# A change to a kernel

A Trainium2 kernel in Tile for eight cores. Each change is traced through the code before it is run; then its result is given, and at the end why.

## The inputs

From the reference program:

~~~python
kernel_name = 'mk_adj_preln_d1_adj_r2_5d7581'
_drawn_inputs = setup_float32
def setup_float32(seed: int=0):
    np.random.seed(seed)
    _w = jnp.asarray
    def _rec_inputs():
        import jax
        import jax.numpy as jnp
        _gk = jax.random.key(0)
        x = 7.22e-05 + 1 * jax.random.normal(jax.random.fold_in(_gk, 1), (64, 128, 512), jnp.float32)
        _a = jax.random.bernoulli(jax.random.fold_in(_gk, 2), 0.03125, (128, 128))
        _a = jnp.logical_or(_a, jnp.swapaxes(_a, -1, -2))
        _a = jnp.logical_or(_a, jnp.eye(128, dtype=bool))
        _af = _a.astype(jnp.float32)
        _af = _af * jax.random.uniform(jax.random.fold_in(_gk, 3), (128, 128), jnp.float32, 0.05, 0.108252)
        adj = _af
        return (x, adj)
    x, adj = _rec_inputs()
    def _L0_gnn_setup():
        import jax, jax.numpy as jnp
        import numpy as np
        def _ada_gcn(xn, weight, bias):
            N, B, L = xn.shape
            x_norm = xn / jnp.maximum(jnp.linalg.norm(xn, axis=-1, keepdims=True), 1e-12)
            mean_sim = jnp.einsum('nbl,mbl->nm', x_norm, x_norm) / B
            k = max(int(N * 0.3), 1)
            _, idx = jax.lax.top_k(mean_sim, k + 1)
            rows = jnp.arange(N)[:, None]
            non_self = idx != rows
            order = jnp.cumsum(non_self.astype(jnp.int32), axis=1) - 1
            keep = non_self & (order < k)
            mask = jnp.zeros((N, N), dtype=bool).at[jnp.broadcast_to(rows, idx.shape), idx].set(keep)
            A = jnp.where(mask, mean_sim, jnp.zeros((), mean_sim.dtype))
            deg = A.sum(axis=0)
            dinv = jnp.where(deg > 0, jax.lax.rsqrt(deg), jnp.zeros((), deg.dtype))
            An = dinv[:, None] * A * dinv[None, :]
            xw = jnp.einsum('nbl,lo->nbo', xn, weight)
            out = jnp.einsum('sd,sbl->dbl', An, xw) + bias
            return out
        key = jax.random.key(0)
        k1, k2 = jax.random.split(key)
        B, L, N = (32, 128, 512)
        x = jax.random.normal(k1, (B, L, N), dtype=jnp.float32)
        limit = float(np.sqrt(6.0 / (L + L)))
        weight = jax.random.uniform(k2, (L, L), dtype=jnp.float32, minval=-limit, maxval=limit)
        bias = jnp.zeros((L,), dtype=jnp.float32)
        return {'x': x, 'weight': weight, 'bias': bias}
    _L0_gnn_all = _L0_gnn_setup()
    _L0_gnn_in = {k: v for k, v in _L0_gnn_all.items() if k in ('bias',)}
    del _L0_gnn_all
    return {'x': x, 'adj': adj, 'L0_gnn_bias': _L0_gnn_in['bias']}
def setup_float32(seed=0):
    import zlib
    import numpy as np
    out = dict(_drawn_inputs(seed))
    spreads = {'L0_gnn_bias': (0.0, 0.1)}
    factors = {}
    for name, (base, spread) in spreads.items():
        noise = np.random.default_rng([zlib.crc32(name.encode()), seed]).standard_normal(out[name].shape)
        drawn = base * np.exp(spread * noise) if base else spread * noise
        out[name] = jnp.asarray(drawn.astype(out[name].dtype))
    for name, factor in factors.items():
        out[name] = (out[name] * factor).astype(out[name].dtype)
    return out
def setup_inputs():
    return {k: jnp.asarray(v).astype(jnp.bfloat16) for k, v in setup_float32(0).items()}
~~~

## The kernel

This version passes the check below.

~~~python
from concourse import bass, mybir
from concourse.libnrt import PhysicalAddress, get_dma_mask_from_physical, logical_to_physical_core_id
F32 = mybir.dt.float32
BF16 = mybir.dt.bfloat16
F16 = mybir.dt.float16
I32 = mybir.dt.int32
ACT = mybir.ActivationFunctionType
ALU = mybir.AluOpType
ENG = mybir.EngineType
NB = 8
N = 512
KSEL = 153
DIAG = 9.0
DVAL = -0.125
AIM = 145
WIN = 16
WARM0, WARM1, WARM2, WARM3 = 14, 2, 9, 5
WARM4 = 0
XW_EARLY, XW_LATE = 1, 5
SPLIT = 4
PIECES = [(0, 0, 256), (0, 256, N)] + [(b, 0, N) for b in range(1, NB)]
FOUR = {ENG.PE, ENG.DVE, ENG.Activation, ENG.Pool}
CORES = [list(range(8))]
SQ_POOL = (1, 2, 4, 5)
G_ACT = (0, 1, 3, 7)
XN_POOL = (1, 2, 3, 4)
MX_POOL = ()
XN_PSUM = (2, 3, 4, 6)
ORDER = (
    "bn0 ag0 bn1 sd0 nm0 g0 rc0 ag1 bn2 nm1 sd1 g1 bn5 hs0 ag2 hs1 rc1 ag5 g2 sd5 bn3 sq0 sd2 du2 nr0 r21 mx0 ag3 "
    "hs2 rc5 iv0 sq1 rc2 sd3 bn6 bc0 nr1 du2 sc0 mx1 rc3 ag6 nm3 iv1 r22 g5 r25 g3 bc1 xn0 sq2 hs5 g6 sc1 sm0 bn7 "
    "nr2 sd6 xn1 mx2 hs3 ag7 sq5 rc6 iv2 bn4 bc2 sd7 sq3 hs6 xn2 nm7 sm1 nr3 g7 ag4 mx3 g4 sm2 nr5 rc7 sd4 iv3 hs4 "
    "hs7 rc4 bc3 mx5 iv5 sq6 xn3 nr6 sq7 bc5 r24 nr7 mx6 sq4 sc5 sm3 iv6 mx7 iv7 nr4 bc7 xn5 bc6 mx4 sc7 sm5 iv4 "
    "xn6 bc4 xn7 sm6 xn4 sm7 sm4 "
)
def input_shard_spec():
    return {"x": (("core_a", "core_b", "hbm"), None, None)}
def exact_topk(nc, cst, sim, a_own):
    tb = cst.tile([64, 1], I32, name="tb")
    cand = cst.tile([64, 1], I32, name="cand")
    bit = cst.tile([64, 1], I32, name="bit")
    cnt = cst.tile([64, 1], F32, name="xcnt")
    m1 = cst.tile([64, N], F32, name="xm1")
    m2 = cst.tile([64, N], F32, name="xm2")
    zero = cst.tile([64, N], F32, name="xzero")
    nc.vector.memset(zero[:], 0.0)
    nc.vector.memset(tb[:], 0)
    for k in range(30, -1, -1):
        nc.vector.tensor_scalar(out=cand[:], in0=tb[:], scalar1=1 << k, scalar2=None, op0=ALU.bitwise_or)
        nc.vector.tensor_scalar(out=m1[:], in0=sim, scalar1=cand[:].bitcast(F32), scalar2=None, op0=ALU.is_ge, op1=ALU.add, accum_out=cnt[:])
        nc.vector.tensor_scalar(out=bit[:], in0=cnt[:], scalar1=float(KSEL), scalar2=None, op0=ALU.is_ge)
        nc.vector.tensor_scalar(out=bit[:], in0=bit[:], scalar1=k, scalar2=None, op0=ALU.logical_shift_left)
        nc.vector.tensor_tensor(out=tb[:], in0=tb[:], in1=bit[:], op=ALU.bitwise_or)
    t = tb[:].bitcast(F32)
    nc.vector.tensor_scalar(out=m1[:], in0=sim, scalar1=t, scalar2=None, op0=ALU.is_gt, op1=ALU.add, accum_out=cnt[:])
    nc.vector.tensor_scalar(out=cnt[:], in0=cnt[:], scalar1=-1.0, scalar2=float(KSEL), op0=ALU.mult, op1=ALU.add)
    nc.vector.tensor_scalar(out=m2[:], in0=sim, scalar1=t, scalar2=None, op0=ALU.is_equal)
    rk = cst.tile([64, N], F32, name="xrk")
    nc.vector.tensor_tensor_scan(out=rk[:], data0=m2[:], data1=zero[:], initial=0.0, op0=ALU.add, op1=ALU.add)
    nc.vector.scalar_tensor_tensor(out=m2[:], in0=rk[:], scalar=cnt[:], in1=m2[:], op0=ALU.is_le, op1=ALU.mult)
    nc.vector.tensor_tensor(out=m1[:], in0=m1[:], in1=m2[:], op=ALU.add)
    nc.vector.tensor_tensor(out=a_own, in0=m1[:], in1=sim, op=ALU.mult)
def kernel(tc, ins, outs):
    nc = tc.nc
    x, adj, bias = ins["x"], ins["adj"], ins["L0_gnn_bias"]
    out = outs[0]
    pools = [tc.sbuf_pool(name="cst", bufs=1)]
    with pools[0] as cst:
        def sb(shape, dt, name):
            return cst.tile(shape, dt, name=name)
        x_sb = [sb([128, N], BF16, f"x{b}") for b in range(NB)]
        w_sb = sb([128, 128], BF16, "w_sb")
        bias_sb = sb([128, 1], BF16, "bias_sb")
        bias_f = sb([128, 1], F32, "bias_f")
        eps = sb([128, 1], F32, "eps")
        tiny = sb([128, 1], F32, "tiny")
        dumb = sb([128, N], BF16, "dumb")
        ones_h = sb([128, 128], BF16, "ones_h")
        tl = sb([128, 1], F32, "tl")
        ident = sb([128, 128], BF16, "ident")
        nident = sb([128, 128], BF16, "nident")
        ident16 = sb([128, 128], F16, "ident16")
        sel = sb([128, 4, 4, 16], F16, "sel")
        pj = sb([128, 8, 16], F32, "pj")
        selj = sb([128, 16], F32, "selj")
        wm = sb([64, WIN, 2], F32, "wm")
        idx = sb([64, N], I32, "idx")
        g = [sb([128, N], BF16, f"g{b}") for b in range(NB)]
        hsq = [sb([128, N], BF16, f"hsq{b}") for b in range(NB)]
        sc = [sb([128, N], BF16, f"sc{b}") for b in range(NB)]
        xn = [sb([128, N], BF16, f"xn{b}") for b in range(NB)]
        xw = [sb([128, 4, 128], BF16, f"xw{b}") for b in range(NB)]
        wb = [sb([128, 128], BF16, f"wb{b}") for b in range(NB)]
        st = [sb([128, 6], F32, f"st{b}") for b in range(NB)]
        mv = [sb([128, 2], F32, f"mv{b}") for b in range(NB)]
        nm = [sb([128, 1], F32, f"nm{b}") for b in range(NB)]
        sd = [sb([128, 1], F32, f"sd{b}") for b in range(NB)]
        rstd = [sb([128, 1], F32, f"rstd{b}") for b in range(NB)]
        r2 = [sb([128, 1], BF16, f"r2{b}") for b in range(NB)]
        nrm = [sb([128, 4], F32, f"nrm{b}") for b in range(NB)]
        nrc = [sb([128, 4], F32, f"nrc{b}") for b in range(NB)]
        inv = [sb([128, 4], BF16, f"inv{b}") for b in range(NB)]
        simp = sb([128, 4, N], F16, "simp")
        recv = sb([128, 4, N], F16, "recv")
        a_own = sb([64, N], BF16, "a_own")
        a_full = sb([128, 4, N], BF16, "a_full")
        big = sb([128, 7, NB, N], BF16, "big")
        res = [sb([128, N], BF16, f"res{b}") for b in range(NB)]
        for b in range(NB):
            nc.sync.dma_start(out=x_sb[b][:], in_=x[b])
        nc.sync.dma_start(out=w_sb[:], in_=adj[:, :])
        nc.sync.dma_start(out=bias_sb[:], in_=bias[:].unsqueeze(1))
        with tc.psum_pool(name="ps_sim", bufs=1) as ps_sim, tc.psum_pool(name="ps_q", bufs=2) as ps_q, \
                tc.psum_pool(name="ps_b", bufs=2) as ps_b, tc.manual_schedule(engines=FOUR):
            nc.vector.memset(eps[:], 1e-5)
            nc.vector.memset(tiny[:], 1.2e-38)
            nc.scalar.activation(out=tl[:], in_=eps[:], func=ACT.Sqrt)
            nc.vector.memset(dumb[:], 0.0)
            nc.vector.memset(ones_h[:], 1.0)
            nc.gpsimd.memset(pj[:], 1.0 / 64.0)
            nc.gpsimd.affine_select(out=pj[:], in_=pj[:], pattern=[[-16, 8], [-1, 16]], base=0,
                                    channel_multiplier=1, compare_op=ALU.is_equal, fill=0.0)
            nc.gpsimd.affine_select(out=ident[:], in_=ones_h[:], pattern=[[-1, 128]], base=0,
                                    channel_multiplier=1, compare_op=ALU.is_equal, fill=0.0)
            nc.vector.memset(sel[:], 0.0)
            nc.vector.tensor_reduce(out=selj[:], in_=pj[:].rearrange("p r j -> p j r"), axis=mybir.AxisListType.X, op=ALU.add)
            for c in range(4):
                nc.vector.tensor_copy(out=sel[:, c, c, :], in_=selj[:])
            nc.scalar.copy(out=ident16[:], in_=ident[:])
            nc.vector.tensor_scalar(out=nident[:], in0=ident[:], scalar1=-DIAG, scalar2=None, op0=ALU.mult)
            nc.gpsimd.iota(wm[:], pattern=[[2, WIN], [1, 2]], base=N - 2 * (KSEL - 1), channel_multiplier=0, allow_small_or_imprecise_dtypes=True)
            nc.gpsimd.iota(idx[:], pattern=[[-1, N]], base=N - 1, channel_multiplier=0)
            warm = ps_b.tile([128, N], F32, name="bc")
            def dummies(tile, k):
                for _ in range(k):
                    nc.tensor.matmul(tile[:], dumb[:, 0:128], dumb[:], start=True, stop=True)
            dummies(warm, WARM0)
            def xw_mm(pool, name, b):
                xw_ps = pool.tile([128, N], F32, name=name)
                for c in range(4):
                    nc.tensor.matmul(xw_ps[:, c * 128:(c + 1) * 128], g[b][:, c * 128:(c + 1) * 128], wb[b][:], start=True, stop=True)
                nc.scalar.copy(out=xw[b][:], in_=xw_ps[:].rearrange("p (c o) -> p c o", c=4))
            sim_ps = [ps_sim.tile([128, N], F32, name=f"sim{c}") for c in range(4)]
            ssq, bc = {}, {}
            sims = [int(w[2]) for w in ORDER.split() if w[:2] == "sm"]
            for word in ORDER.split():
                kind, b = word[:-1], int(word[-1])
                if kind == "bn":
                    nc.vector.bn_stats(out=st[b][:], in_=x_sb[b][:])
                elif kind == "ag":
                    nc.vector.bn_aggr(out=mv[b][:], in_=st[b][:])
                elif kind == "nm":
                    nc.gpsimd.tensor_scalar(out=nm[b][:], in0=mv[b][:, 0:1], scalar1=-1.0, scalar2=1.0, op0=ALU.mult, op1=ALU.mult)
                elif kind == "sd":
                    nc.scalar.activation(out=sd[b][:], in_=mv[b][:, 1:2], func=ACT.Sqrt, bias=eps[:])
                elif kind == "rc":
                    nc.vector.reciprocal(out=rstd[b][:], in_=sd[b][:])
                elif kind == "g" and b in G_ACT:
                    nc.scalar.activation(out=g[b][:], in_=x_sb[b][:], func=ACT.Relu, bias=nm[b][:])
                elif kind == "g":
                    nc.vector.tensor_scalar(out=g[b][:], in0=x_sb[b][:], scalar1=mv[b][:, 0:1], scalar2=0.0, op0=ALU.subtract, op1=ALU.max)
                elif kind == "r2":
                    nc.gpsimd.tensor_tensor(out=r2[b][:], in0=rstd[b][:], in1=rstd[b][:], op=ALU.mult)
                elif kind == "hs" and b in SQ_POOL:
                    nc.gpsimd.tensor_tensor(out=hsq[b][:], in0=g[b][:], in1=g[b][:], op=ALU.mult)
                elif kind == "hs":
                    nc.scalar.activation(out=hsq[b][:], in_=g[b][:], func=ACT.Square, scale=rstd[b][:])
                elif kind == "sq":
                    ssq[b] = ps_q.tile([128, 4], F32, name="ssq")
                    wcol = r2[b][:] if b in SQ_POOL else ones_h[:, 0:1]
                    for c in range(4):
                        nc.tensor.matmul(ssq[b][:, c:c + 1], hsq[b][:, c * 128:(c + 1) * 128], wcol, start=True, stop=True)
                elif kind == "nr":
                    nc.scalar.activation(out=nrm[b][:], in_=ssq[b][:], func=ACT.Sqrt)
                elif kind == "mx":
                    (nc.gpsimd if b in MX_POOL else nc.vector).tensor_scalar_max(out=nrc[b][:], in0=nrm[b][:], scalar1=1e-12)
                elif kind == "iv":
                    with nc.allow_low_precision(reason="inverse norms feed bf16 products"):
                        nc.vector.reciprocal(out=inv[b][:], in_=nrc[b][:])
                elif kind == "bc":
                    bc[b] = ps_b.tile([128, N], F32, name="bc")
                    for c in range(4):
                        nc.tensor.matmul(bc[b][:, c * 128:(c + 1) * 128], inv[b][:, c:c + 1].to_broadcast([128, 128]), ident[:], start=True, stop=True)
                elif kind == "sc":
                    nc.scalar.activation(out=sc[b][:], in_=bc[b][:], func=ACT.Copy, scale=rstd[b][:])
                elif kind == "xn" and b in XN_PSUM:
                    nc.vector.scalar_tensor_tensor(out=xn[b][:], in0=g[b][:], scalar=rstd[b][:], in1=bc[b][:], op0=ALU.mult, op1=ALU.mult)
                elif kind == "xn":
                    (nc.gpsimd if b in XN_POOL else nc.vector).tensor_tensor(out=xn[b][:], in0=g[b][:], in1=sc[b][:], op=ALU.mult)
                elif kind == "du":
                    dummies(sim_ps[0], b)
                elif kind == "sm" and b != sims[-2]:
                    for c in range(4):
                        w = N - c * 128
                        for bb in (sims[-2:] if b == sims[-1] else [b]):
                            nc.tensor.matmul(sim_ps[c][:, 0:w], xn[bb][:, c * 128:(c + 1) * 128], xn[bb][:, c * 128:],
                                             start=(bb == sims[0]), stop=(bb == sims[-1]))
                        if b == sims[0]:
                            nc.tensor.matmul(sim_ps[c][:, 0:128], ident[:], nident[:], start=False, stop=False)
            def lower(tile, slot, c, n):
                nc.tensor.matmul(tile[:, slot * 128:(slot + 1) * 128], simp[:, c, n * 128:(n + 1) * 128], ident16[:], start=True, stop=True)
            for c in (0, 2):
                nc.scalar.copy(out=simp[:, c, c * 128:], in_=sim_ps[c][:, 0:N - c * 128])
            for c in (1, 3):
                nc.vector.tensor_copy(out=simp[:, c, c * 128:], in_=sim_ps[c][:, 0:N - c * 128])
            t0 = ps_b.tile([128, N], F32, name="bc")
            t1 = ps_b.tile([128, N], F32, name="bc")
            for n in range(1, 4):
                lower(t0, n - 1, 0, n)
            for n in range(2, 4):
                lower(t1, n - 2, 1, n)
            lower(t1, 2, 2, 3)
            nc.scalar.copy(out=simp[:, 1:4, 0:128], in_=t0[:, 0:384].rearrange("p (c n) -> p c n", c=3))
            nc.vector.tensor_copy(out=simp[:, 2:4, 128:256], in_=t1[:, 0:256].rearrange("p (c n) -> p c n", c=2))
            nc.vector.tensor_copy(out=simp[:, 3, 256:384], in_=t1[:, 256:384])
            nc.vector.tensor_copy(out=bias_f[:], in_=bias_sb[:])
            for b in range(NB):
                nc.gpsimd.tensor_scalar(out=wb[b][:], in0=w_sb[:], scalar1=rstd[b][:], scalar2=1.0, op0=ALU.mult, op1=ALU.mult)
            for b in range(XW_EARLY):
                xw_mm(ps_b, "bc", b)
        parts = ((0, 1, 0, N), (1, 2, 128, N), (2, 3, 256, N), (1, 4, 0, 128), (2, 4, 128, 256), (3, 4, 256, N))
        with tc.collective(replica_groups=CORES, shared_outs=[recv[:]], sems=len(parts)) as cc:
            incs = [cc.remote_dma_broadcast_einops(recv[:, c0:c1, n0:n1], simp[:, c0:c1, n0:n1], remote_sem=sem, rearrange="R (S j) c n -> S (R j) c n")
                    for (c0, c1, n0, n1), sem in zip(parts, cc.sems)]
            for (c0, c1, n0, n1), sem, inc in zip(parts, cc.sems, incs):
                cc.wait_inc(sem, inc, acquire=[recv[:, c0:c1, n0:n1]])
        with tc.psum_pool(name="ps2", bufs=1) as ps2, tc.psum_pool(name="psw", bufs=2) as psw, \
                tc.manual_schedule(engines={ENG.PE, ENG.DVE, ENG.Activation}):
            def small(name, n=1, dt=F32):
                return sb([64, n], dt, name)
            sum_ps = ps2.tile([64, N], F32, name="sum_ps")
            val_ps = ps2.tile([64, N], F32, name="val_ps")
            nok_ps = ps2.tile([1, 1], F32, name="nok_ps")
            dum_ps = ps2.tile([128, N], F32, name="dum_ps")
            dummies(dum_ps, WARM4)
            for ps in (sum_ps, val_ps):
                for c in range(4):
                    nc.tensor.matmul(ps[:], sel[:, c].rearrange("p a b -> p (a b)"), recv[:, c, :], start=(c == 0), stop=(c == 3))
            tst, tmv, tnm = small("tst", 6), small("tmv", 2), small("tnm")
            e, ek, var, tsd, e511, gk = small("e"), small("ek"), small("var"), small("tsd"), small("e511"), small("gk", 3)
            tau, cnt, ssum, okr = small("tau", 4), small("cnt", 3), small("ssum"), small("okr", 1, BF16)
            v16, j16, jact = small("v16", N, F16), small("j16", N, F16), small("jact", N, F16)
            order, vals, below = small("order", N), small("vals", N), small("below", N)
            m16, thr, jw, jo = small("m16", WIN), small("thr"), sb([64, WIN, 2], F32, "jw"), sb([64, WIN, 2], BF16, "jo")
            nok = sb([1, 1], I32, "nok")
            nc.vector.bn_stats(out=tst[:], in_=sum_ps[:])
            nc.vector.bn_aggr(out=tmv[:], in_=tst[:])
            nc.vector.tensor_scalar(out=tnm[:], in0=tmv[:, 0:1], scalar1=-1.0, scalar2=None, op0=ALU.mult)
            nc.vector.tensor_scalar(out=e[:], in0=tmv[:, 0:1], scalar1=-DVAL, scalar2=None, op0=ALU.add)
            nc.vector.scalar_tensor_tensor(out=ek[:], in0=e[:], scalar=-1.0 / (N - 1), in1=e[:], op0=ALU.mult, op1=ALU.mult)
            nc.vector.tensor_scalar(out=e511[:], in0=e[:], scalar1=1.0 / (N - 1), scalar2=None, op0=ALU.mult)
            nc.vector.tensor_scalar(out=var[:], in0=tmv[:, 1:2], scalar1=ek[:], scalar2=0.0, op0=ALU.add, op1=ALU.max)
            nc.scalar.activation(out=v16[:], in_=sum_ps[:], func=ACT.Identity, bias=tnm[:])
            nc.scalar.activation(out=tsd[:], in_=var[:], func=ACT.Sqrt, scale=float(N) / (N - 1))
            nc.vector.scalar_tensor_tensor(out=order[:].bitcast(I32), in0=val_ps[:].bitcast(I32), scalar=-N, in1=idx[:],
                                           op0=ALU.bitwise_and, op1=ALU.bitwise_or)
            nc.scalar.copy(out=vals[:], in_=sum_ps[:])
            for b in range(XW_EARLY, XW_LATE):
                xw_mm(psw, "xw_ps", b)
            nc.vector.scalar_tensor_tensor(out=tau[:, 0:1], in0=tsd[:], scalar=0.527, in1=e511[:], op0=ALU.mult, op1=ALU.add)
            for k, gain in enumerate((1.0, 0.7, 0.6)):
                nc.vector.tensor_scalar(out=gk[:, k:k + 1], in0=tsd[:], scalar1=gain / (0.347 * (N - 1)), scalar2=None, op0=ALU.mult)
            for k in range(3):
                nc.vector.tensor_scalar(out=j16[:], in0=v16[:], scalar1=tau[:, k:k + 1], scalar2=-float(AIM), op0=ALU.is_ge, op1=ALU.add, accum_out=cnt[:, k:k + 1])
                if k == 2:
                    nc.vector.tensor_tensor(out=tau[:, 2:3], in0=tau[:, 2:3], in1=tmv[:, 0:1], op=ALU.add)
                nc.vector.scalar_tensor_tensor(out=tau[:, k + 1:k + 2], in0=cnt[:, k:k + 1], scalar=gk[:, k:k + 1], in1=tau[:, k:k + 1], op0=ALU.mult, op1=ALU.add)
            nc.scalar.activation(out=jact[:], in_=order[:], func=ACT.Sign, scale=-1.0, bias=tau[:, 3:4], accum_out=ssum[:])
            nc.vector.scalar_tensor_tensor(out=below[:], in0=order[:], scalar=tau[:, 3:4], in1=order[:], op0=ALU.is_lt, op1=ALU.mult)
            for b in range(XW_LATE, NB):
                xw_mm(psw, "xw_ps", b)
            nc.vector.max(out=m16[:, 0:8], in_=below[:])
            nc.vector.tensor_scalar(out=jo[:], in0=wm[:], scalar1=ssum[:], scalar2=0.0, op0=ALU.is_equal, op1=ALU.add, accum_out=okr[:])
            nc.vector.match_replace(out=below[:], in_to_replace=m16[:, 0:8], in_values=below[:], imm_value=-1.0)
            dummies(dum_ps, WARM1)
            nc.tensor.matmul(nok_ps[:], okr[:], ones_h[0:64, 0:1], start=True, stop=True)
            nc.scalar.copy(out=nok[:], in_=nok_ps[:])
            nc.vector.max(out=m16[:, 8:16], in_=below[:])
            nok_reg = nc.values_load(nok[0:1, 0:1], engines=[ENG.DVE], min_val=0, max_val=64)
            nc.vector.scalar_tensor_tensor(out=jw[:], in0=wm[:], scalar=ssum[:], in1=m16[:].unsqueeze(2).to_broadcast([64, WIN, 2]), op0=ALU.is_equal, op1=ALU.mult, accum_out=thr[:])
            nc.vector.scalar_tensor_tensor(out=a_own[:], in0=order[:], scalar=thr[:], in1=vals[:], op0=ALU.is_ge, op1=ALU.mult)
            dummies(dum_ps, WARM2)
            with tc.If(nok_reg < 64):
                exact_topk(nc, cst, vals[:], a_own[:])
        with tc.collective(replica_groups=CORES, shared_outs=[a_full[:]], sems=4) as cc:
            for c in range(4):
                inc = cc.remote_dma_broadcast_einops(a_full[:, c, :], a_own[16 * c:16 * c + 16, :], remote_sem=cc.sems[c], repeat="R j n -> S (R j) n")
            for c in range(4):
                cc.wait_inc(cc.sems[c], inc, acquire=[a_full[:, c, :]])
        ar = [sb([128, N], BF16, f"ar{c}") for c in range(4)]
        ds, dr, dinv = (sb([128, 4], F32, f"d{k}") for k in range(3))
        dhi = sb([128, 4], BF16, "dhi")
        dcol = sb([128, N], F32, "dcol")
        y = [sb([128, N], F32, f"y{b}") for b in range(NB)]
        with tc.psum_pool(name="ps3", bufs=1) as ps3, tc.psum_pool(name="ps4", bufs=4) as ps4, \
                tc.manual_schedule(engines={ENG.PE, ENG.DVE, ENG.Activation}):
            degs = ps3.tile([128, 4], F32, name="degs")
            dbc = [ps3.tile([128, 256], F32, name=f"dbc{h}") for h in range(2)]
            dum3 = ps3.tile([128, N], F32, name="dum3")
            for k in range(4):
                for c in range(4):
                    nc.tensor.matmul(degs[:, c:c + 1], a_full[:, k, c * 128:(c + 1) * 128], ones_h[:, 0:1], start=(k == 0 and c == 0), stop=(k == 3 and c == 3))
            dummies(dum3, WARM3)
            def row_scale(c, h):
                hs = slice(h * 256, h * 256 + 256)
                if c == 3:
                    nc.scalar.activation(out=ar[c][:, hs], in_=a_full[:, c, hs], func=ACT.Copy, scale=dinv[:, c:c + 1])
                else:
                    nc.vector.tensor_scalar(out=ar[c][:, hs], in0=a_full[:, c, hs], scalar1=dinv[:, c:c + 1], scalar2=None, op0=ALU.mult)
            nc.scalar.activation(out=ds[:], in_=degs[:], func=ACT.Sqrt, bias=tiny[:])
            nc.vector.reciprocal(out=dr[:], in_=ds[:])
            nc.vector.scalar_tensor_tensor(out=dhi[:], in0=degs[:], scalar=0.0, in1=dr[:], op0=ALU.is_gt, op1=ALU.mult)
            nc.vector.scalar_tensor_tensor(out=dinv[:], in0=degs[:], scalar=0.0, in1=dr[:], op0=ALU.is_gt, op1=ALU.mult)
            for c in range(4):
                nc.tensor.matmul(dbc[c // 2][:, (c % 2) * 128:(c % 2 + 1) * 128], dhi[:, c:c + 1].to_broadcast([128, 128]), ident[:], start=True, stop=True)
            def col_factors(h):
                nc.scalar.copy(out=dcol[:, h * 256:h * 256 + 256], in_=dbc[h][:])
            def scaled(b, lo, hi, o_ps):
                nc.vector.tensor_tensor(out=y[b][:, lo:hi], in0=o_ps[:, lo:hi], in1=dcol[:, lo:hi], op=ALU.mult)
            def added(b, lo, hi):
                nc.vector.scalar_tensor_tensor(out=res[b][:, lo:hi], in0=y[b][:, lo:hi], scalar=bias_f[:], in1=x_sb[b][:, lo:hi], op0=ALU.add, op1=ALU.add)
            o_ps = {}
            for i, (b, lo, hi) in enumerate(PIECES):
                if i < 2:
                    for c in range(3 - i):
                        row_scale(c, i)
                    row_scale(3, i)
                    col_factors(i)
                o_ps[i] = ps4.tile([128, N], F32, name="o_ps")
                if i == 1:
                    scaled(*PIECES[0], o_ps[0])
                    row_scale(2, 1)
                    added(*PIECES[0])
                for c in range(4):
                    nc.tensor.matmul(o_ps[i][:, lo:hi], xw[b][:, c, :], ar[c][:, lo:hi], start=(c == 0), stop=(c == 3))
                if i:
                    scaled(b, lo, hi, o_ps[i])
                    added(b, lo, hi)
        sends = PIECES
        near, far = (1, 2, 3), (4, 5, 6, 7)
        with tc.collective(replica_groups=CORES, shared_outs=[big[:]], sems=len(sends) + SPLIT) as cc:
            for arm in tc.SwitchCoreId([ENG.Pool, ENG.SP], n=128):
                rank = arm.logical % 8
                if rank:
                    dst = PhysicalAddress.from_phys(
                        logical_to_physical_core_id(arm.logical - rank, arm.node_id_4, trn_type="TRN2"))
                    mask = get_dma_mask_from_physical(arm.pa.phys, dst.phys)
                    for i, (b, lo, hi) in enumerate(sends):
                        sem = cc.sems[len(sends) + i if i < SPLIT and rank in far else i]
                        cc.remote_dma(big[:, rank - 1, b, lo:hi], res[b][:, lo:hi],
                                      remote_sem=sem, pid=dst.pnc, routing_id=dst.rid, dma_engine_mask=mask)
                else:
                    cc.wait_entry_barrier(synchronizes=[big[:]])
                    inc = {}
                    for r in range(1, 8):
                        me = logical_to_physical_core_id(arm.logical - rank + r, arm.node_id_4, trn_type="TRN2")
                        inc[r] = bin(get_dma_mask_from_physical(me, arm.pa.phys)).count("1")
                    def take(i, ranks, sem):
                        b, lo, hi = sends[i]
                        r0, r1 = ranks[0], ranks[-1] + 1
                        cc.wait_inc(sem, sum(inc[r] for r in ranks), acquire=[big[:, r0 - 1:r1 - 1, b, lo:hi]])
                        nc.sync.dma_start(out=out[r0 * NB:r1 * NB].rearrange("(r b) l n -> l r b n", b=NB)[:, :, b, lo:hi],
                                          in_=big[:, r0 - 1:r1 - 1, b, lo:hi])
                    def own(i):
                        b, lo, hi = sends[i]
                        nc.sync.dma_start(out=out[b, :, lo:hi], in_=res[b][:, lo:hi])
                    def from_near(i):
                        take(i, near, cc.sems[i])
                    def from_far(i):
                        take(i, far, cc.sems[len(sends) + i])
                    for step, i in ((own, 0), (own, 1), (from_near, 0), (own, 2), (from_near, 1), (from_far, 0), (from_far, 1),
                                    (from_near, 2), (own, 3), (from_far, 2), (from_near, 3), (own, 4), (from_far, 3)):
                        step(i)
                    for i in range(SPLIT, len(sends)):
                        take(i, near + far, cc.sems[i])
                        if i + 1 < len(sends):
                            own(i + 1)
~~~

## The check

Each version is built for the chip and then run in the instruction-level simulator with its race detector on. The run must end, and the outputs must be finite and agree with the reference within bounds. A version can fail by a data race, a semaphore race, a deadlock, NaN or inf, wrong values, a read of memory that it has not written, or a refusal by the build. The simulator fills memory that was never written with NaN and refuses most reads of bytes that still belong to an earlier tile. Tile gives a tile its slot at its first write; tiles of one tag take their slots in the order in which the code first writes them, while other ready work may be reordered; a deadlock over slots is found when the kernel is built.

## Change 1, to the kernel above

~~~diff
--- before.py
+++ after.py
@@ -17,6 +17,9 @@
 WARM0, WARM1, WARM2, WARM3 = 14, 2, 9, 5
 WARM4 = 0
 XW_EARLY, XW_LATE = 1, 5
+GAINS = (1.0, 0.7, 0.6)
+PART = 64
+MID, RAD = float(N - 2 * (KSEL - 1) + WIN) - 0.5, float(WIN) - 0.5
 SPLIT = 4
 PIECES = [(0, 0, 256), (0, 256, N)] + [(b, 0, N) for b in range(1, NB)]
 FOUR = {ENG.PE, ENG.DVE, ENG.Activation, ENG.Pool}
@@ -35,7 +38,7 @@
 )
 def input_shard_spec():
     return {"x": (("core_a", "core_b", "hbm"), None, None)}
-def exact_topk(nc, cst, sim, a_own):
+def exact_topk(nc, cst, sim, order):
     tb = cst.tile([64, 1], I32, name="tb")
     cand = cst.tile([64, 1], I32, name="cand")
     bit = cst.tile([64, 1], I32, name="bit")
@@ -59,7 +62,8 @@
     nc.vector.tensor_tensor_scan(out=rk[:], data0=m2[:], data1=zero[:], initial=0.0, op0=ALU.add, op1=ALU.add)
     nc.vector.scalar_tensor_tensor(out=m2[:], in0=rk[:], scalar=cnt[:], in1=m2[:], op0=ALU.is_le, op1=ALU.mult)
     nc.vector.tensor_tensor(out=m1[:], in0=m1[:], in1=m2[:], op=ALU.add)
-    nc.vector.tensor_tensor(out=a_own, in0=m1[:], in1=sim, op=ALU.mult)
+    nc.vector.tensor_tensor(out=sim, in0=m1[:], in1=sim, op=ALU.mult)
+    nc.vector.memset(order, 3e38)
 def kernel(tc, ins, outs):
     nc = tc.nc
     x, adj, bias = ins["x"], ins["adj"], ins["L0_gnn_bias"]
@@ -241,52 +245,68 @@
             tau, cnt, ssum, okr = small("tau", 4), small("cnt", 3), small("ssum"), small("okr", 1, BF16)
             v16, j16, jact = small("v16", N, F16), small("j16", N, F16), small("jact", N, F16)
             order, vals, below = small("order", N), small("vals", N), small("below", N)
-            m16, thr, jw, jo = small("m16", WIN), small("thr"), sb([64, WIN, 2], F32, "jw"), sb([64, WIN, 2], BF16, "jo")
+            m16, thr, jw, off = small("m16", WIN), small("thr"), sb([64, WIN, 2], F32, "jw"), small("off")
+            omid, orad = small("omid"), small("orad")
             nok = sb([1, 1], I32, "nok")
+            done = [0]
+            def ranked(k):
+                lo, hi = done[0] * PART, (done[0] + k) * PART
+                nc.vector.scalar_tensor_tensor(out=order[:, lo:hi].bitcast(I32), in0=val_ps[:, lo:hi].bitcast(I32), scalar=-N,
+                                               in1=idx[:, lo:hi], op0=ALU.bitwise_and, op1=ALU.bitwise_or)
+                done[0] += k
             nc.vector.bn_stats(out=tst[:], in_=sum_ps[:])
             nc.vector.bn_aggr(out=tmv[:], in_=tst[:])
             nc.vector.tensor_scalar(out=tnm[:], in0=tmv[:, 0:1], scalar1=-1.0, scalar2=None, op0=ALU.mult)
             nc.vector.tensor_scalar(out=e[:], in0=tmv[:, 0:1], scalar1=-DVAL, scalar2=None, op0=ALU.add)
+            ranked(1)
             nc.vector.scalar_tensor_tensor(out=ek[:], in0=e[:], scalar=-1.0 / (N - 1), in1=e[:], op0=ALU.mult, op1=ALU.mult)
             nc.vector.tensor_scalar(out=e511[:], in0=e[:], scalar1=1.0 / (N - 1), scalar2=None, op0=ALU.mult)
             nc.vector.tensor_scalar(out=var[:], in0=tmv[:, 1:2], scalar1=ek[:], scalar2=0.0, op0=ALU.add, op1=ALU.max)
+            ranked(2)
             nc.scalar.activation(out=v16[:], in_=sum_ps[:], func=ACT.Identity, bias=tnm[:])
             nc.scalar.activation(out=tsd[:], in_=var[:], func=ACT.Sqrt, scale=float(N) / (N - 1))
-            nc.vector.scalar_tensor_tensor(out=order[:].bitcast(I32), in0=val_ps[:].bitcast(I32), scalar=-N, in1=idx[:],
-                                           op0=ALU.bitwise_and, op1=ALU.bitwise_or)
             nc.scalar.copy(out=vals[:], in_=sum_ps[:])
             for b in range(XW_EARLY, XW_LATE):
                 xw_mm(psw, "xw_ps", b)
+            nc.vector.memset(omid[:], -MID)
+            nc.vector.memset(orad[:], -RAD)
             nc.vector.scalar_tensor_tensor(out=tau[:, 0:1], in0=tsd[:], scalar=0.527, in1=e511[:], op0=ALU.mult, op1=ALU.add)
-            for k, gain in enumerate((1.0, 0.7, 0.6)):
-                nc.vector.tensor_scalar(out=gk[:, k:k + 1], in0=tsd[:], scalar1=gain / (0.347 * (N - 1)), scalar2=None, op0=ALU.mult)
+            nc.vector.tensor_scalar(out=gk[:, 0:1], in0=tsd[:], scalar1=GAINS[0] / (0.347 * (N - 1)), scalar2=None, op0=ALU.mult)
             for k in range(3):
+                if k:
+                    ranked(1)
                 nc.vector.tensor_scalar(out=j16[:], in0=v16[:], scalar1=tau[:, k:k + 1], scalar2=-float(AIM), op0=ALU.is_ge, op1=ALU.add, accum_out=cnt[:, k:k + 1])
                 if k == 2:
                     nc.vector.tensor_tensor(out=tau[:, 2:3], in0=tau[:, 2:3], in1=tmv[:, 0:1], op=ALU.add)
+                else:
+                    nc.vector.tensor_scalar(out=gk[:, k + 1:k + 2], in0=tsd[:], scalar1=GAINS[k + 1] / (0.347 * (N - 1)), scalar2=None, op0=ALU.mult)
+                    ranked(1)
                 nc.vector.scalar_tensor_tensor(out=tau[:, k + 1:k + 2], in0=cnt[:, k:k + 1], scalar=gk[:, k:k + 1], in1=tau[:, k:k + 1], op0=ALU.mult, op1=ALU.add)
             nc.scalar.activation(out=jact[:], in_=order[:], func=ACT.Sign, scale=-1.0, bias=tau[:, 3:4], accum_out=ssum[:])
             nc.vector.scalar_tensor_tensor(out=below[:], in0=order[:], scalar=tau[:, 3:4], in1=order[:], op0=ALU.is_lt, op1=ALU.mult)
+            nc.scalar.activation(out=off[:], in_=ssum[:], func=ACT.Abs, bias=omid[:])
+            nc.scalar.activation(out=okr[:], in_=off[:], func=ACT.Relu, bias=orad[:])
+            nc.tensor.matmul(nok_ps[:], okr[:], ones_h[0:64, 0:1], start=True, stop=True)
+            nc.scalar.copy(out=nok[:], in_=nok_ps[:])
+            nc.vector.max(out=m16[:, 0:8], in_=below[:])
+            nc.vector.match_replace(out=below[:], in_to_replace=m16[:, 0:8], in_values=below[:], imm_value=-1.0)
+            nc.vector.max(out=m16[:, 8:16], in_=below[:])
+            nok_reg = nc.values_load(nok[0:1, 0:1], engines=[ENG.DVE], min_val=0, max_val=64 * N)
+            with tc.If(nok_reg > 0):
+                exact_topk(nc, cst, vals[:], order[:])
+            nc.vector.scalar_tensor_tensor(out=jw[:], in0=wm[:], scalar=ssum[:], in1=m16[:].unsqueeze(2).to_broadcast([64, WIN, 2]), op0=ALU.is_equal, op1=ALU.mult, accum_out=thr[:])
+            for h in range(2):
+                hs = slice(h * 256, h * 256 + 256)
+                nc.vector.scalar_tensor_tensor(out=a_own[:, hs], in0=order[:, hs], scalar=thr[:], in1=vals[:, hs], op0=ALU.is_ge, op1=ALU.mult)
             for b in range(XW_LATE, NB):
                 xw_mm(psw, "xw_ps", b)
-            nc.vector.max(out=m16[:, 0:8], in_=below[:])
-            nc.vector.tensor_scalar(out=jo[:], in0=wm[:], scalar1=ssum[:], scalar2=0.0, op0=ALU.is_equal, op1=ALU.add, accum_out=okr[:])
-            nc.vector.match_replace(out=below[:], in_to_replace=m16[:, 0:8], in_values=below[:], imm_value=-1.0)
-            dummies(dum_ps, WARM1)
-            nc.tensor.matmul(nok_ps[:], okr[:], ones_h[0:64, 0:1], start=True, stop=True)
-            nc.scalar.copy(out=nok[:], in_=nok_ps[:])
-            nc.vector.max(out=m16[:, 8:16], in_=below[:])
-            nok_reg = nc.values_load(nok[0:1, 0:1], engines=[ENG.DVE], min_val=0, max_val=64)
-            nc.vector.scalar_tensor_tensor(out=jw[:], in0=wm[:], scalar=ssum[:], in1=m16[:].unsqueeze(2).to_broadcast([64, WIN, 2]), op0=ALU.is_equal, op1=ALU.mult, accum_out=thr[:])
-            nc.vector.scalar_tensor_tensor(out=a_own[:], in0=order[:], scalar=thr[:], in1=vals[:], op0=ALU.is_ge, op1=ALU.mult)
             dummies(dum_ps, WARM2)
-            with tc.If(nok_reg < 64):
-                exact_topk(nc, cst, vals[:], a_own[:])
-        with tc.collective(replica_groups=CORES, shared_outs=[a_full[:]], sems=4) as cc:
-            for c in range(4):
-                inc = cc.remote_dma_broadcast_einops(a_full[:, c, :], a_own[16 * c:16 * c + 16, :], remote_sem=cc.sems[c], repeat="R j n -> S (R j) n")
-            for c in range(4):
-                cc.wait_inc(cc.sems[c], inc, acquire=[a_full[:, c, :]])
+        with tc.collective(replica_groups=CORES, shared_outs=[a_full[:]], sems=8) as cc:
+            parts = [(c, slice(h * 256, h * 256 + 256)) for h in range(2) for c in range(4)]
+            for (c, hs), sem in zip(parts, cc.sems):
+                inc = cc.remote_dma_broadcast_einops(a_full[:, c, hs], a_own[16 * c:16 * c + 16, hs], remote_sem=sem, repeat="R j n -> S (R j) n")
+            for (c, hs), sem in zip(parts, cc.sems):
+                cc.wait_inc(sem, inc, acquire=[a_full[:, c, hs]])
         ar = [sb([128, N], BF16, f"ar{c}") for c in range(4)]
         ds, dr, dinv = (sb([128, 4], F32, f"d{k}") for k in range(3))
         dhi = sb([128, 4], BF16, "dhi")
@@ -297,9 +317,10 @@
             degs = ps3.tile([128, 4], F32, name="degs")
             dbc = [ps3.tile([128, 256], F32, name=f"dbc{h}") for h in range(2)]
             dum3 = ps3.tile([128, N], F32, name="dum3")
-            for k in range(4):
-                for c in range(4):
-                    nc.tensor.matmul(degs[:, c:c + 1], a_full[:, k, c * 128:(c + 1) * 128], ones_h[:, 0:1], start=(k == 0 and c == 0), stop=(k == 3 and c == 3))
+            for h in range(2):
+                for k in range(4):
+                    for c in (2 * h, 2 * h + 1):
+                        nc.tensor.matmul(degs[:, c:c + 1], a_full[:, k, c * 128:(c + 1) * 128], ones_h[:, 0:1], start=(k == 0 and c == 0), stop=(k == 3 and c == 3))
             dummies(dum3, WARM3)
             def row_scale(c, h):
                 hs = slice(h * 256, h * 256 + 256)
@@ -309,8 +330,8 @@
                     nc.vector.tensor_scalar(out=ar[c][:, hs], in0=a_full[:, c, hs], scalar1=dinv[:, c:c + 1], scalar2=None, op0=ALU.mult)
             nc.scalar.activation(out=ds[:], in_=degs[:], func=ACT.Sqrt, bias=tiny[:])
             nc.vector.reciprocal(out=dr[:], in_=ds[:])
+            nc.vector.scalar_tensor_tensor(out=dinv[:], in0=degs[:], scalar=0.0, in1=dr[:], op0=ALU.is_gt, op1=ALU.mult)
             nc.vector.scalar_tensor_tensor(out=dhi[:], in0=degs[:], scalar=0.0, in1=dr[:], op0=ALU.is_gt, op1=ALU.mult)
-            nc.vector.scalar_tensor_tensor(out=dinv[:], in0=degs[:], scalar=0.0, in1=dr[:], op0=ALU.is_gt, op1=ALU.mult)
             for c in range(4):
                 nc.tensor.matmul(dbc[c // 2][:, (c % 2) * 128:(c % 2 + 1) * 128], dhi[:, c:c + 1].to_broadcast([128, 128]), ident[:], start=True, stop=True)
             def col_factors(h):
~~~

### Trace

1. The hunks, in order.
 - Constants `GAINS`, `PART = 64`, `MID`, `RAD`.
 - `exact_topk` takes `order`, writes its product into `sim` and sets `order` to 3e38.
 - Selection: `jo` goes; `off`, `omid`, `orad` [64,1] F32 are added. `ranked(k)` writes `order` in 64-column parts from `val_ps` and `idx`. `gk` is computed one column at a time. `okr` now comes from two ACT instructions, and the `If` moves ahead of `jw` and `a_own`. `a_own` is written in two halves, `xw_mm` of 5 to 7 moves behind, and the `WARM1` dummies go.
 - Collective: 8 semaphores, one per (c, half) of `a_full`.
 - `degs` loop reordered by half; `dinv` and `dhi` swapped.

2. Constants. `wm` starts at N - 2*152 = 208 and its 16x2 values with steps 2 and 1 cover 208 to 239. `MID` = 208 + 16 - 0.5 = 223.5 and `RAD` = 15.5. So |ssum - 223.5| <= 15.5 holds exactly for 208 to 239. With ssum = 208 the ACT chain gives 15.5 - 15.5 = 0; with 207 it gives 1; with 240 it gives 1. The test means the same as the old window count, apart from the partial steps of ssum that neither accepts as a match. Closed by `omid = -MID`, `orad = -RAD`.

3. `exact_topk`. `m1` and `m2` are finished before `tensor_tensor(out=sim, in0=m1, in1=sim)`, an elementwise product over identical addresses. Then `memset(order, 3e38)`. Afterwards `a_own` takes `order >= thr` times `vals`. `thr` sums products of `m16` at matching counts; finite `m16` values are far below 3e38, so every column passes and `vals` carries the mask. The branch is consistent. It is all on DVE, as the register is, and Tile places the waits. `order` and `sim` are F32 SBUF operands.

4. `ranked(k)`. The body is:
 `lo, hi = done[0] * PART, (done[0] + k) * PART` and `done[0] += k`.
 Does the set of calls cover columns 0 to 511? That takes 512 / 64 = 8 parts. Calls by hand:
 - after `e`: `ranked(1)`, columns 0:64, done = 1.
 - after `var`: `ranked(2)`, columns 64:192, done = 3.
 - loop k = 0: `if k:` is false. `k == 2` is false, so the `else` runs `gk[:, 1:2]` and `ranked(1)`, columns 192:256, done = 4.
 - loop k = 1: `if k:` is true, `ranked(1)`, columns 256:320, done = 5. The `else` then runs `gk[:, 2:3]` and `ranked(1)`, columns 320:384, done = 6.
 - loop k = 2: `if k:` is true, `ranked(1)`, columns 384:448, done = 7. The `k == 2` arm only adds `tmv` to `tau[:, 2:3]` and has no `ranked`.
 The end is 7 parts, 448 columns.

5. Does anything else write `order[:, 448:512]`? The old full-width line `nc.vector.scalar_tensor_tensor(out=order[:].bitcast(I32), ...)` is among the removed lines. The only other writer is `nc.vector.memset(order, 3e38)` inside `exact_topk`, inside the `If`. Its condition depends on `ssum`, which is itself made from `order`. So 64 columns on 64 partitions have no writer before the first read.

6. The first read is
 `nc.scalar.activation(out=jact[:], in_=order[:], func=ACT.Sign, scale=-1.0, bias=tau[:, 3:4], accum_out=ssum[:])`,
 which takes all 512 columns. The DVE `below` reads the same `order[:]`. `order` comes from `small("order", N)`, a tile of `cst` with bufs=1 and a name of its own. No loop reuses it, and `cst` stays open over the whole kernel. The bytes therefore are not left from an earlier tile of that pool; they are simply never written, and the simulator holds NaN there.

7. What would follow if the read went on? Sign over NaN columns spoils `ssum`, then `off`, `okr`, `nok_ps` and the integer `nok`, on which DVE branches. `below` gets NaN in 64 columns too. That is a consequence of the read in step 6, which comes earlier. It does not depend on the schedule: the missing part is missing from the instruction list.

8. `gk` and `tau`. `gk[:, 0:1]` is written before the loop, column 1 at k = 0 and column 2 at k = 1, each before its use. `tau[:, 3:4]` is written at k = 2. All three columns are covered, unlike `order`.

9. New operands. `ranked` reads `val_ps` as its one PSUM tensor, with `idx` in SBUF; the Trainium skill's PSUM page allows one PSUM tensor input to a VectorE instruction. The slices start at multiples of 256 bytes, and `sum_ps` and `val_ps` are separate tiles, each of one full 2 KiB bank (512 F32). ACT reads `sum_ps` while DVE reads `val_ps`, so those two can overlap without sharing a bank. `okr` is BF16 but in SBUF, so the 4-byte rule for PSUM writes does not touch it. No fault here.

10. The moved `If`. `nok` is read by DVE through `values_load`, after the ACT copy that writes it; the producer chain is ACT, PE, ACT. PE and ACT work for `xw_mm` of 5 to 7 now stands after it, on `psw` with two slots. Each `xw_ps` is read by its ACT copy in program order, so a slot is freed before its third user. No cycle appears: nothing before the `If` needs an `xw` of 5 to 7.

11. Collective. `parts` lists (0,h0),(1,h0),(2,h0),(3,h0) and then the same four for h1. Both loops zip the same list with the same 8 `cc.sems`, one increment source per semaphore. `inc` is that of the last call, and all eight transfers have the shape 16 x 256, so their counts agree. The regions acquired, c by half, together cover all of `a_full`. Rebinding `parts` comes after the first collective is finished with it. Closed.

12. `degs`. h = 0 takes columns 0 and 1 over k = 0 to 3, then h = 1 takes 2 and 3. `start` is true only at k = 0, c = 0, still the first matmul in the bank. The Trainium skill's PSUM page says a first-marked matmul clears the bits of the whole bank, so columns 1, 2 and 3 overwrite on their first matmul and add afterwards. `stop` falls on k = 3, c = 3, the last. `dinv` before `dhi` is a plain swap of two readers of `degs` and `dr`.

13. Weighing. The only fault is certain on every schedule: `order[:, 448:512]` is read by the Sign activation without a writer, since seven parts of 64 are issued where eight are needed. It precedes the branch, the collective and the outputs. The forecast is a failure by a read of memory that was never written. NaN carried onward through `ssum` is the neighbouring description of the same event and the main alternative letter, because the simulator fills such bytes with NaN.

Verdict before the run: it reads memory that it has not written, or goes out of bounds (chance of passing: 2 in 100).

### Result

The version read memory that it had not written, or went out of bounds.

~~~text
concourse.bass_interp.WorkerFailure: Worker process crashed during simulation: 1 (exit code 1), 2 (exit code 1), 3 (exit code 1), 4 (exit code 1), 5 (exit code 1), 6 (exit code 1), 7 (exit code 1), 8 (exit code 1)
Worker 1 raised RuntimeError: Attempt to read data for sbuf tensor order_609 (id: 167) accessed memory that's partially uninitialized
(The other workers' errors are in this exception's `raised`, and on stderr.)
~~~

## Trying a fix

Steps 4 to 6 found this fault: the message's partially uninitialized tensor order_609 is `order`, whose columns 448:512 have no writer. A repair must supply the eighth part before the Sign activation; the `k == 2` arm, alone without a part of its own, is the natural place.

~~~diff
--- before.py
+++ after.py
@@ -279,4 +279,5 @@
                 if k == 2:
                     nc.vector.tensor_tensor(out=tau[:, 2:3], in0=tau[:, 2:3], in1=tmv[:, 0:1], op=ALU.add)
+                    ranked(1)
                 else:
                     nc.vector.tensor_scalar(out=gk[:, k + 1:k + 2], in0=tsd[:], scalar1=GAINS[k + 1] / (0.347 * (N - 1)), scalar2=None, op0=ALU.mult)
~~~

The parts now number 1 + 2 + 1 + 2 + 2 = 8, and 8 x 64 = 512 columns, so every column of `order` is written before `jact` and `below` read it, with no slice past the end. No space or semaphore is added. The remaining risk is a fault hidden behind the first one, in the `If` that now has work after it or in the eight-way collective; the code shows none, so a pass is likely. Chance of passing: 88 in 100.

The patched version passed the check.

The pass confirms that the missing eighth part was the only fault that the check meets in this version. The patch cures it: columns 448:512 now get their true values, nothing is reordered, and every part of the change stays, the moved `If` and the eight-semaphore collective included. The patched version was not run on a chip.

## Why change 1 failed

The rule that decides it is the check's own: a read of memory never written by an instruction such as this activation is refused, even where only part of the bytes read lacks a writer. Before the change one full-width instruction wrote all of `order`, so no count of parts could fall short.

A chip could be harmed too (not run): by the code, 64 columns of leftover SBUF bytes would enter `ssum` and `below` and, where the `If` is not taken, the comparison that makes `a_own`.

The trace in hindsight. The forecast was right. Step 4 decided it by its count of the parts and step 5 by excluding any other earlier writer; both recount correctly. Step 11 is false in "one increment source per semaphore": `repeat=` is a push, so all eight senders add 2 to every receiver's semaphore. Eight equal transfers still agree in count, so its conclusion survives. Step 7, on the NaN that would follow, describes a continuation that was not run, because the read was refused first. Step 2 is false in "partial steps of ssum that neither accepts": the new test is a range and accepts any value from 208 to 239, a fractional one too, while the old `is_equal` matched every whole value there, odd ones included. A sum of signs is whole, so the two tests still agree. The result settles the doubt between a refused read and NaN carried onward. The patched version passes with the hunks of steps 10 to 12 in place, in line with their finding of no fault, though no run tested any of them alone.

To carry over. When one full-width write is split into consecutive parts issued from several places, including branches of an unrolled loop, sum over every trip the parts issued before the first full read and compare the total with the width of that read.
